# A change to a kernel

A Trainium2 kernel in raw Bass. Each change is traced through the code before it is run; then its result is given, and at the end why.

## The inputs

The reference program's inputs, by name, type and shape:

~~~text
x: float32 [64, 64, 1024]
cond_128: float32 [64, 128]
fside_S_0: float32 [64]
L0_cond_weight: float32 [64, 16, 9]
L0_cond_c_weight: float32 [64, 128]
L0_ffn_kernel: float32 [1024, 1024]
L0_ffn_bias: float32 [1024]
~~~

## The kernel

This version passes the check below.

~~~python
from contextlib import ExitStack
import concourse.bass as bass
from concourse import mybir
ALU = mybir.AluOpType
ACT = mybir.ActivationFunctionType
F32 = mybir.dt.float32
F32R = mybir.dt.float32r
BF16 = mybir.dt.bfloat16
I16 = mybir.dt.int16
AX_X = mybir.AxisListType.X
P = 128
N, C, L = 64, 64, 1024
GROUPS, TAPS, C_DIM = 4, 9, 128
CG = C // GROUPS
Q = P // CG
BLOCKS = L // Q
WIN = BLOCKS + 1
PAD = TAPS // 2
NS = P // CG
TILES = N // NS * GROUPS
F = 1024
HALF = 512
NH = HALF // BLOCKS
JH = HALF // P
TINY = 2.0 ** -126
LAG = (2, 4)
TAIL = LAG[1] + 1
XWIN, XSPLIT, LEVELS, YRING, ORING, RSRING = 4, 3, 6, 5, 5, 8
KB = F // P
K_INT = 4
ACT_K = (1, 3)
DVE_K = (0, 2, 4, 5, 6, 7)
WARM = 2
LAST = TILES - 1
def build(nc, xw, xr, wt, cond_t, cw_t, cond_bias, ker, bias, out):
    with ExitStack() as ctx:
        def sb(name, shape, dt):
            return ctx.enter_context(nc.sbuf_tensor(name, shape, dt))
        def ps(name, shape, dt=F32):
            return ctx.enter_context(nc.psum_tensor(name, shape, dt))
        def sem(name):
            return ctx.enter_context(nc.semaphore(name))
        ident = sb("ident", [P, P], F32)
        ident_b = sb("ident_b", [P, P], BF16)
        ones = sb("ones", [P, P], F32)
        mask = sb("mask", [P, NS], F32)
        same = sb("same", [P, CG], F32)
        same_b = sb("same_b", [P, Q, CG], F32)
        warm = sb("warm", [P, 2], F32)
        select = sb("select", [P, N], F32R)
        w_raw = sb("w_raw", [P, 2, Q, GROUPS, CG], F32)
        w_hi = sb("w_hi", [P, 2, GROUPS, Q, CG], F32R)
        w_lo = sb("w_lo", [P, 2, GROUPS, Q, CG], F32R)
        condt = sb("condt", [C_DIM, N], F32)
        cond2 = sb("cond2", [C_DIM, 2, N], F32)
        cwt = sb("cwt", [C_DIM, C], F32)
        cbias = sb("cbias", [1, C], F32)
        ctx_r = sb("ctx_r", [P, C], F32R)
        ctx2 = sb("ctx2", [P, GROUPS, Q, CG], F32R)
        k_raw = sb("k_raw", [P, KB, Q * P], F32)
        k_max = sb("k_max", [P, KB], F32)
        k_scale = sb("k_scale", [P, KB], F32)
        k_inv = sb("k_inv", [P, KB], F32)
        k_int = sb("k_int", [P, K_INT, Q * P], I16)
        k_scale_b = sb("k_scale_b", [P, F], F32)
        kq = sb("kq", [P, Q, F], BF16)
        b_row = sb("b_row", [P, F], F32)
        b_stat = sb("b_stat", [P, 4], F32)
        b_int = sb("b_int", [P, F], I16)
        bq = sb("bq", [P, F], F32)
        xwin = sb("xwin", [P, XWIN, NS * WIN], F32)
        x_hi = sb("x_hi", [P, XSPLIT, NS, WIN], F32R)
        x_lo = sb("x_lo", [P, XSPLIT, NS, WIN], F32R)
        col_max = sb("col_max", [P, 2, NS, Q], F32)
        scale8 = sb("scale8", [P, 2, NS], F32)
        inv8 = sb("inv8", [P, 2, NS], F32)
        picked = sb("picked", [P, 2, NS], F32)
        row_scale = sb("row_scale", [P, RSRING], F32)
        a_int = sb("a_int", [P, 2, NS * BLOCKS], I16)
        a_t = sb("a_t", [P, LEVELS, Q, NS, CG], BF16)
        y = sb("y", [P, YRING, F], F32)
        y_max = sb("y_max", [P, 2], F32)
        y_scale = sb("y_scale", [P, 2], F32)
        y_inv = sb("y_inv", [P, 2], F32)
        y_int = sb("y_int", [P, 2, F], I16)
        o_sb = sb("o_sb", [P, ORING, F], F32)
        conv_ps = ps("conv_ps", [P, 2, 2, HALF])
        dense_ps = ps("dense_ps", [P, 2, HALF])
        small_ps = ps("small_ps", [P, HALF])
        spread_ps = small_ps[:, 0:NS * Q]
        cmax_ps = small_ps[:, NS * Q:NS * Q + NS]
        rmax_ps = small_ps[:, NS * Q + NS:NS * Q + 2 * NS]
        turn_ps = ps("turn_ps", [P, NS, P], I16)
        s = {name: sem(name) for name in (
            "cond_in", "b_in", "ones_made", "ident_made", "ident_b_made", "warm_made",
            "mask_made", "same_made", "same_b_made", "select_made", "cond_made", "ctx_mm",
            "ctx_rounded", "ctx_made", "w_hi_made", "w_lo_made",
            "k_max_made", "k_scale_made", "k_inv_made", "k_rounded_dve", "k_rounded_act",
            "k_turned", "k_taken", "b_max_made", "b_scale_made", "b_inv_made",
            "b_rounded", "b_made",
            "hi_made", "lo_made", "conv_made", "col_max_made", "col_max_masked",
            "max_spread", "row_max_made", "scale_made", "picked_made", "inv_made", "a_rounded", "a_rounded_dve", "a_turned",
            "a_made", "dense_made0", "dense_made1", "scaled0", "scaled1", "biased0", "biased1",
            "y_max_made", "y_scale_made", "y_inv_made", "y_rounded", "y_dequantised", "o_made", "last_rounded", "last_made")}
        w_in = [sem(f"w_in{i}") for i in range(2)]
        xwin_in = [sem(f"xwin_in{i}") for i in range(XWIN)]
        k_in = [sem(f"k_in{i}") for i in range(KB // 2)]
        x_in = [sem(f"x_in{i}") for i in range(ORING)]
        stored = [sem(f"stored{i}") for i in range(ORING)]
        def conv_cols(at):
            return conv_ps[:, at].rearrange("p h (n b) -> p (h n) b", b=BLOCKS)
        block = ctx.enter_context(nc.Block())
        def wait(eng, name, value):
            if value > 0:
                eng.wait_ge(s[name] if isinstance(name, str) else name, value)
        def there(t):
            return 0 <= t < TILES
        def half(h):
            return slice(h * HALF, (h + 1) * HALF)
        def nth(t, ring):
            return 16 * (t // ring + 1)
        def k_bank(user):
            return dense_ps[:, user % 2 if user < 5 else 1, :]
        K_USERS = (0, 1, 2, 3, "scale0", 4, 5, 6, 7, "scale1")
        def k_taken_of(what):
            return K_USERS.index(what) + 1 if what in K_USERS else 0
        @block.sync
        def _(sp):
            def load_k(pair):
                sp.dma_start(k_raw[:, 2 * pair:2 * pair + 2, :],
                             ker[2 * pair:2 * pair + 2].rearrange("f p d -> p f d")
                             ).then_inc(k_in[pair], 16)
            def load_xwin(t):
                wait(sp, "lo_made", t - XWIN + 1)
                sp.dma_start(xwin[:, t % XWIN, :], xw[t]).then_inc(xwin_in[t % XWIN], 16)
            for ch in range(2):
                sp.dma_start(w_raw[:, ch].rearrange("p q g o -> p (q g o)"), wt[ch]
                             ).then_inc(w_in[ch], 16)
            load_xwin(0)
            load_k(0)
            load_k(1)
            load_xwin(1)
            load_k(2)
            load_k(3)
            load_xwin(2)
            sp.dma_start(b_row[:], bias.partition_broadcast(P)).then_inc(s["b_in"], 16)
            load_xwin(3)
            def load_x(t):
                at = t % ORING
                if t >= ORING:
                    sp.wait_ge(stored[at], nth(t - ORING, ORING))
                sp.dma_start(o_sb[:, at, :], xr[t]).then_inc(x_in[at], 16)
            def store(t):
                sp.wait_ge(s["o_made"], t + 1)
                sp.dma_start(out[t], o_sb[:, t % ORING, :]).then_inc(stored[t % ORING], 16)
            def store_last():
                for h in range(2):
                    sp.wait_ge(s["last_made"], h + 1)
                    sp.dma_start(out[LAST][:, half(h)], o_sb[:, LAST % ORING, half(h)]
                                 ).then_inc(stored[LAST % ORING], 16)
            for k in range(1, TILES + TAIL + 1):
                if XWIN <= k + XWIN - 1 < TILES:
                    load_xwin(k + XWIN - 1)
                if there(k - TAIL + 2):
                    load_x(k - TAIL + 2)
                if 0 <= k - TAIL - 1 < LAST:
                    store(k - TAIL - 1)
            store_last()
            for at in range(ORING):
                sp.wait_ge(stored[at], nth(LAST - (LAST - at) % ORING, ORING)
                           + 16 * (at == LAST % ORING))
        @block.gpsimd
        def _(pool):
            pool.memset(ones[:], 1.0).then_inc(s["ones_made"], 1)
            pool.wait_ge(s["ones_made"], 1)
            pool.affine_select(out=ident[:], in_=ones[:], compare_op=ALU.is_equal, fill=0.0,
                               base=0, pattern=[[-1, P]], channel_multiplier=1
                               ).then_inc(s["ident_made"], 1)
            def split_w(ch):
                pool.wait_ge(s["w_hi_made"], ch + 1)
                pool.tensor_tensor(w_lo[:, ch], w_raw[:, ch].rearrange("p q g o -> p g q o"),
                                   w_hi[:, ch].bitcast(F32), ALU.subtract
                                   ).then_inc(s["w_lo_made"], 1)
            def split(t):
                wait(pool, "hi_made", t + 1)
                wait(pool, "conv_made", t - XSPLIT + 1)
                at = t % XSPLIT
                pool.tensor_tensor(x_lo[:, at].rearrange("p n b -> p (n b)"),
                                   xwin[:, t % XWIN, :],
                                   x_hi[:, at].bitcast(F32).rearrange("p n b -> p (n b)"),
                                   ALU.subtract).then_inc(s["lo_made"], 1)
            def add_x(t):
                at = t % ORING
                wait(pool, "y_dequantised", t + 1)
                pool.wait_ge(x_in[at], nth(t, ORING))
                pool.tensor_tensor(o_sb[:, at, :], y[:, t % YRING, :], o_sb[:, at, :], ALU.add
                                   ).then_inc(s["o_made"], 1)
            for ch in range(2):
                split_w(ch)
            for t in range(2):
                split(t)
            for k in range(TILES + TAIL):
                if there(k + 2):
                    split(k + 2)
                if 0 <= k - TAIL < LAST:
                    add_x(k - TAIL)
        @block.scalar
        def _(act):
            act.dma_start(condt[:], cond_t).then_inc(s["cond_in"], 16)
            act.dma_start(cwt[:], cw_t).then_inc(s["cond_in"], 16)
            act.dma_start(cbias[:], cond_bias.unsqueeze(0)).then_inc(s["cond_in"], 16)
            act.wait_ge(s["ones_made"], 1)
            act.activation(warm[:], ones[:, 0:2], ACT.Copy, scale=ones[:, 2:3]
                           ).then_inc(s["warm_made"], 1)
            act.wait_ge(s["ident_made"], 1)
            act.copy(ident_b[:], ident[:]).then_inc(s["ident_b_made"], 1)
            for part in range(2):
                rows = slice(part * N, (part + 1) * N)
                act.copy(select[rows, :], ident[rows, rows]).then_inc(s["select_made"], 1)
            act.wait_ge(s["cond_in"], 48)
            act.copy(cond2[:], condt[:].unsqueeze(1).to_broadcast([C_DIM, 2, N])
                     ).then_inc(s["cond_made"], 1)
            for ch in range(2):
                act.wait_ge(w_in[ch], 16)
                act.copy(w_hi[:, ch], w_raw[:, ch].rearrange("p q g o -> p g q o")
                         ).then_inc(s["w_hi_made"], 1)
            def round_x(t):
                wait(act, xwin_in[t % XWIN], nth(t, XWIN))
                wait(act, "conv_made", t - XSPLIT + 1)
                wait(act, "lo_made", t - XSPLIT + 1)
                act.copy(x_hi[:, t % XSPLIT].rearrange("p n b -> p (n b)"),
                         xwin[:, t % XWIN, :]).then_inc(s["hi_made"], 1)
            def k_round(fb):
                act.wait_ge(s["k_inv_made"], fb // 2 + 1)
                act.activation(k_int[:, fb % K_INT], k_raw[:, fb, :], ACT.Copy,
                               scale=k_inv[:, fb:fb + 1]).then_inc(s["k_rounded_act"], 1)
            def k_take(user):
                act.wait_ge(s["k_turned"], user + 1)
                what = K_USERS[user]
                if what in ("scale0", "scale1"):
                    ins = act.copy(k_scale_b[:, half(int(what[-1]))], k_bank(user))
                else:
                    ins = act.copy(kq[:, :, what * P:(what + 1) * P],
                                   k_bank(user).bitcast(I16).rearrange("b (q f) -> b q f", q=Q))
                ins.then_inc(s["k_taken"], 1)
            def bias_levels():
                act.wait_ge(s["b_inv_made"], 1)
                act.activation(b_int[:], b_row[:], ACT.Copy, scale=b_stat[:, 2:3]
                               ).then_inc(s["b_rounded"], 1)
                act.wait_ge(s["b_rounded"], 1)
                act.activation(bq[:], b_int[:], ACT.Copy, scale=b_stat[:, 1:2]
                               ).then_inc(s["b_made"], 1)
            def take_levels(t):
                wait(act, "a_turned", t + 1)
                wait(act, "dense_made0", t - LEVELS + 1)
                wait(act, "dense_made1", t - LEVELS + 1)
                act.copy(a_t[:, t % LEVELS].rearrange("b q j o -> b j q o"),
                         turn_ps[:].rearrange("b j (q o) -> b j q o", q=Q)
                         ).then_inc(s["a_made"], 1)
            def round_levels(t):
                at = t % 2
                wait(act, "inv_made", t + 1)
                wait(act, "a_turned", t - 1)
                for n in range(NS // 2, NS):
                    ins = act.activation(a_int[:, at, n * BLOCKS:(n + 1) * BLOCKS],
                                         conv_cols(at)[:, n, :], ACT.Copy,
                                         scale=inv8[:, at, n:n + 1])
                ins.then_inc(s["a_rounded"], 1)
            def quantise(t):
                wait(act, "y_inv_made", t + 1)
                wait(act, "y_dequantised", t - 1)
                act.activation(y_int[:, t % 2], y[:, t % YRING, :], ACT.Copy,
                               scale=y_inv[:, t % 2:t % 2 + 1]).then_inc(s["y_rounded"], 1)
                wait(act, "y_rounded", t + 1)
                act.activation(y[:, t % YRING, :], y_int[:, t % 2], ACT.Copy,
                               scale=y_scale[:, t % 2:t % 2 + 1]).then_inc(s["y_dequantised"], 1)
            def quantise_last():
                at = LAST % 2
                wait(act, "y_inv_made", LAST + 1)
                wait(act, "y_dequantised", LAST - 1)
                for h in range(2):
                    act.activation(y_int[:, at, half(h)], y[:, LAST % YRING, half(h)], ACT.Copy,
                                   scale=y_inv[:, at:at + 1]).then_inc(s["last_rounded"], 1)
            round_x(0)
            k_round(1)
            k_take(0)
            k_take(1)
            round_x(1)
            for k in range(TILES + TAIL - 1):
                if k == 2:
                    take_levels(1)
                    k_take(5)
                    k_take(6)
                    round_x(4)
                    bias_levels()
                elif k == 3:
                    k_take(7)
                    k_take(8)
                    take_levels(2)
                    round_x(5)
                else:
                    if k == 4:
                        k_take(9)
                    if there(k - 1):
                        take_levels(k - 1)
                    if there(k + 2):
                        round_x(k + 2)
                if k == 0:
                    k_round(3)
                    k_take(2)
                    k_take(3)
                    k_take(4)
                if there(k - TAIL):
                    quantise(k - TAIL)
                if there(k):
                    round_levels(k)
            quantise_last()
        @block.tensor
        def _(pe):
            def warm_up():
                for i in range(WARM):
                    pe.matmul(dense_ps[:, 1, :].rearrange("p (i f) -> p i f", f=P), ident[:],
                              ident[:].unsqueeze(1).to_broadcast([P, JH, P]),
                              start=True, stop=True)
            pe.wait_ge(s["ident_made"], 1)
            warm_up()
            pe.wait_ge(s["cond_made"], 1)
            pe.matmul(small_ps[:, 0:C], cond2[:].rearrange("d p n -> d (p n)"), cwt[:],
                      start=True, stop=False)
            pe.matmul(small_ps[:, 0:C], ones[0:1, :], cbias[:], start=False, stop=True
                      ).then_inc(s["ctx_mm"], 1)
            warm_up()
            def conv(t):
                at, g, n0 = t % 2, t % GROUPS, t // GROUPS * NS
                x_at = t % XSPLIT
                wait(pe, "a_rounded_dve", t - 1)
                wait(pe, "a_rounded", t - 1)
                wait(pe, "hi_made", t + 1)
                for hs in range(2):
                    ns = slice(n0 + hs * NH, n0 + (hs + 1) * NH)
                    mm = pe.matmul(
                        conv_ps[:, at, hs, :].rearrange("p (n b) -> p n b", n=NH),
                        ctx2[:, g].rearrange("k q o -> k (q o)"),
                        select[:, ns].unsqueeze(2).to_broadcast([P, NH, BLOCKS]),
                        start=True, stop=False, skip_group_check=True)
                for x, w in ((x_hi, w_hi), (x_hi, w_lo), (x_lo, w_hi)):
                    if x is x_lo:
                        wait(pe, "lo_made", t + 1)
                    for ch in range(2):
                        for hs in range(2):
                            mm = pe.matmul(
                                conv_ps[:, at, hs, :].rearrange("p (n b) -> p n b", n=NH),
                                w[:, ch, g].rearrange("p q o -> p (q o)"),
                                x[:, x_at, hs * NH:(hs + 1) * NH, ch:ch + BLOCKS],
                                start=False, stop=False, skip_group_check=True)
                mm.then_inc(s["conv_made"], 1)
            def spread_max(t):
                wait(pe, "col_max_masked", t + 1)
                if t == 0:
                    pe.wait_ge(s["same_b_made"], 1)
                pe.matmul(spread_ps, same_b[:].rearrange("p q o -> p (q o)"),
                          col_max[:, t % 2].rearrange("p n q -> p (n q)"),
                          start=True, stop=True).then_inc(s["max_spread"], 1)
            def turn_levels(t):
                wait(pe, "a_rounded_dve", t + 1)
                wait(pe, "a_rounded", t + 1)
                wait(pe, "a_made", t)
                for j in range(NS):
                    mm = pe.transpose(turn_ps[:, j, :].bitcast(BF16),
                                      a_int[:, t % 2, j * BLOCKS:(j + 1) * BLOCKS].bitcast(BF16),
                                      ident_b[:])
                mm.then_inc(s["a_turned"], 1)
            def dense(t, h):
                wait(pe, "a_made", t + 1)
                wait(pe, f"biased{h}", t)
                if t == 0:
                    pe.wait_ge(s["k_taken"], k_taken_of(f"scale{h}"))
                for q in range(Q):
                    mm = pe.matmul(dense_ps[:, h, :],
                                   a_t[:, t % LEVELS, q].rearrange("b j o -> b (j o)"),
                                   kq[:, q, half(h)], start=(q == 0), stop=(q == Q - 1))
                mm.then_inc(s[f"dense_made{h}"], 1)
            def k_turn(user):
                wait(pe, "k_taken", user if user > 5 else user - 1)
                what = K_USERS[user]
                if what in ("scale0", "scale1"):
                    h = int(what[-1])
                    pe.wait_ge(s["k_inv_made"], 2 * (h + 1))
                    for j in range(JH):
                        f = h * JH + j
                        mm = pe.matmul(k_bank(user)[:, j * P:(j + 1) * P],
                                       k_scale[:, f:f + 1].to_broadcast([P, P]), ident[:],
                                       start=True, stop=True)
                else:
                    if what in ACT_K:
                        pe.wait_ge(s["k_rounded_act"], ACT_K.index(what) + 1)
                    else:
                        pe.wait_ge(s["k_rounded_dve"], DVE_K.index(what) + 1)
                    for q in range(Q):
                        mm = pe.transpose(
                            k_bank(user).bitcast(BF16)[:, q * P:(q + 1) * P],
                            k_int[:, what % K_INT, q * P:(q + 1) * P].bitcast(BF16), ident_b[:])
                mm.then_inc(s["k_turned"], 1)
            pe.wait_ge(s["ident_b_made"], 1)
            pe.wait_ge(s["w_lo_made"], 2)
            pe.wait_ge(s["select_made"], 2)
            pe.wait_ge(s["ctx_made"], 2)
            def k_turns(first, last):
                for user in range(first, last + 1):
                    k_turn(user)
            for k in range(TILES + LAG[1]):
                if k == 4:
                    k_turn(9)
                if there(k):
                    conv(k)
                if k == 0:
                    k_turns(0, 1)
                if k == 1:
                    k_turns(2, 4)
                if k == 3:
                    k_turns(7, 8)
                if k in (2, 3, TILES):
                    dense(k - LAG[0], 0)
                    if k == TILES:
                        dense(k - LAG[1], 1)
                    turn_levels(k - 1)
                    if k == 2:
                        k_turns(5, 6)
                    if there(k):
                        spread_max(k)
                elif k == 1:
                    spread_max(k)
                    turn_levels(k - 1)
                else:
                    if there(k - 1):
                        turn_levels(k - 1)
                    if there(k - LAG[0]):
                        dense(k - LAG[0], 0)
                    if there(k):
                        spread_max(k)
                    if there(k - LAG[1]):
                        dense(k - LAG[1], 1)
        @block.vector
        def _(dve):
            dve.wait_ge(s["ident_made"], 1)
            dve.tensor_reduce(mask[:], ident[:].rearrange("p (q o) -> p q o", q=Q), AX_X, ALU.add
                              ).then_inc(s["mask_made"], 1)
            dve.tensor_reduce(same[:], ident[:].rearrange("p (q o) -> p o q", q=Q), AX_X, ALU.add
                              ).then_inc(s["same_made"], 1)
            dve.wait_ge(s["same_made"], 1)
            dve.tensor_copy(same_b[:], same[:].unsqueeze(1).to_broadcast([P, Q, CG])
                            ).then_inc(s["same_b_made"], 1)
            dve.wait_ge(s["ctx_mm"], 1)
            dve.tensor_copy(ctx_r[:], small_ps[:, 0:C]).then_inc(s["ctx_rounded"], 1)
            dve.wait_ge(s["ctx_rounded"], 1)
            dve.tensor_copy(ctx2[0:N], ctx_r[0:N].bitcast(F32).rearrange("k (g o) -> k g o", g=GROUPS)
                            .unsqueeze(2).to_broadcast([N, GROUPS, Q, CG])
                            ).then_inc(s["ctx_made"], 1)
            dve.tensor_tensor(
                ctx2[N:P],
                small_ps[N:P, 0:C].rearrange("k (g o) -> k g o", g=GROUPS)
                .unsqueeze(2).to_broadcast([N, GROUPS, Q, CG]),
                ctx_r[N:P].bitcast(F32).rearrange("k (g o) -> k g o", g=GROUPS)
                .unsqueeze(2).to_broadcast([N, GROUPS, Q, CG]), ALU.subtract
                ).then_inc(s["ctx_made"], 1)
            def k_levels(pair):
                fs = slice(2 * pair, 2 * pair + 2)
                dve.wait_ge(k_in[pair], 16)
                dve.tensor_reduce(k_max[:, fs], k_raw[:, fs, :], AX_X, ALU.max,
                                  apply_absolute_value=True).then_inc(s["k_max_made"], 1)
                dve.wait_ge(s["k_max_made"], pair + 1)
                dve.tensor_scalar(k_scale[:, fs], k_max[:, fs], 1.0 / 127, TINY, ALU.mult,
                                  ALU.max).then_inc(s["k_scale_made"], 1)
                dve.wait_ge(s["k_scale_made"], pair + 1)
                dve.reciprocal(k_inv[:, fs], k_scale[:, fs]).then_inc(s["k_inv_made"], 1)
                dve.wait_ge(s["k_inv_made"], pair + 1)
                for fb in (2 * pair, 2 * pair + 1):
                    if fb in DVE_K:
                        wait(dve, "k_taken", k_taken_of(fb - K_INT))
                        dve.tensor_scalar(k_int[:, fb % K_INT], k_raw[:, fb, :],
                                          k_inv[:, fb:fb + 1], None, ALU.mult
                                          ).then_inc(s["k_rounded_dve"], 1)
            def bias_scale():
                dve.wait_ge(s["b_in"], 16)
                dve.tensor_reduce(b_stat[:, 0:1], b_row[:], AX_X, ALU.max,
                                  apply_absolute_value=True).then_inc(s["b_max_made"], 1)
                dve.wait_ge(s["b_max_made"], 1)
                dve.tensor_scalar(b_stat[:, 1:2], b_stat[:, 0:1], 1.0 / 32767, TINY, ALU.mult,
                                  ALU.max).then_inc(s["b_scale_made"], 1)
                dve.wait_ge(s["b_scale_made"], 1)
                dve.reciprocal(b_stat[:, 2:3], b_stat[:, 1:2]).then_inc(s["b_inv_made"], 1)
            def scale_half(t, h):
                wait(dve, f"dense_made{h}", t + 1)
                dve.scalar_tensor_tensor(out=dense_ps[:, h, :], in0=dense_ps[:, h, :],
                                         scalar=row_scale[:, t % RSRING:t % RSRING + 1],
                                         in1=k_scale_b[:, half(h)],
                                         op0=ALU.mult, op1=ALU.mult).then_inc(s[f"scaled{h}"], 1)
            def add_bias(t, h):
                wait(dve, f"scaled{h}", t + 1)
                wait(dve, "b_made", 1)
                wait(dve, "o_made", t - YRING + 1)
                dve.tensor_tensor(y[:, t % YRING, half(h)], dense_ps[:, h, :], bq[:, half(h)],
                                  ALU.add).then_inc(s[f"biased{h}"], 1)
            def column_max(t):
                wait(dve, "conv_made", t + 1)
                dve.tensor_reduce(cmax_ps,
                                  conv_ps[:, t % 2].rearrange("p h (n b) -> p (h n) b", b=BLOCKS),
                                  AX_X, ALU.max, apply_absolute_value=True
                                  ).then_inc(s["col_max_made"], 1)
                wait(dve, "col_max_made", t + 1)
                wait(dve, "max_spread", t - 1)
                if t == 0:
                    dve.wait_ge(s["mask_made"], 1)
                dve.tensor_tensor(col_max[:, t % 2], cmax_ps.unsqueeze(2).to_broadcast([P, NS, Q]),
                                  mask[:].unsqueeze(1).to_broadcast([P, NS, Q]), ALU.mult
                                  ).then_inc(s["col_max_masked"], 1)
            def levels(t):
                at, r_at = t % 2, t % RSRING
                wait(dve, "max_spread", t + 1)
                dve.tensor_reduce(rmax_ps, spread_ps.rearrange("p (n q) -> p n q", q=Q),
                                  AX_X, ALU.max).then_inc(s["row_max_made"], 1)
                wait(dve, "row_max_made", t + 1)
                dve.tensor_scalar(scale8[:, at], rmax_ps, 1.0 / 127, TINY, ALU.mult,
                                  ALU.max).then_inc(s["scale_made"], 1)
                wait(dve, "scaled1", t - RSRING + 1)
                dve.tensor_tensor_reduce(out=picked[:, at], in0=rmax_ps, in1=mask[:],
                                         scale=1.0 / 127, scalar=0.0, op0=ALU.mult, op1=ALU.add,
                                         accum_out=row_scale[:, r_at:r_at + 1]
                                         ).then_inc(s["picked_made"], 1)
                wait(dve, "scale_made", t + 1)
                dve.reciprocal(inv8[:, at], scale8[:, at]).then_inc(s["inv_made"], 1)
                wait(dve, "inv_made", t + 1)
                wait(dve, "a_turned", t - 1)
                half_n = NS // 2
                dve.tensor_tensor(a_int[:, at, 0:HALF].rearrange("p (n b) -> p n b", b=BLOCKS),
                                  conv_cols(at)[:, 0:half_n, :],
                                  inv8[:, at, 0:half_n].unsqueeze(2)
                                  .to_broadcast([P, half_n, BLOCKS]), ALU.mult
                                  ).then_inc(s["a_rounded_dve"], 1)
            def out_scale(t):
                at = slice(t % 2, t % 2 + 1)
                wait(dve, "biased0", t + 1)
                wait(dve, "biased1", t + 1)
                dve.tensor_reduce(y_max[:, at], y[:, t % YRING, :], AX_X, ALU.max,
                                  apply_absolute_value=True).then_inc(s["y_max_made"], 1)
                wait(dve, "y_max_made", t + 1)
                wait(dve, "y_dequantised", t - 1)
                dve.tensor_scalar(y_scale[:, at], y_max[:, at], 1.0 / 127, TINY, ALU.mult,
                                  ALU.max).then_inc(s["y_scale_made"], 1)
                wait(dve, "y_scale_made", t + 1)
                dve.reciprocal(y_inv[:, at], y_scale[:, at]).then_inc(s["y_inv_made"], 1)
            def add_x_last():
                at, o_at = LAST % 2, LAST % ORING
                dve.wait_ge(x_in[o_at], nth(LAST, ORING))
                for h in range(2):
                    dve.wait_ge(s["last_rounded"], h + 1)
                    dve.scalar_tensor_tensor(out=o_sb[:, o_at, half(h)], in0=y_int[:, at, half(h)],
                                             scalar=y_scale[:, at:at + 1],
                                             in1=o_sb[:, o_at, half(h)],
                                             op0=ALU.mult, op1=ALU.add
                                             ).then_inc(s["last_made"], 1)
            k_levels(0)
            for k in range(TILES + TAIL):
                if there(k):
                    column_max(k)
                if k < 3:
                    k_levels(1 + k)
                if there(k - TAIL):
                    out_scale(k - TAIL)
                if there(k - LAG[0]):
                    scale_half(k - LAG[0], 0)
                if there(k):
                    levels(k)
                if k == 1:
                    bias_scale()
                if there(k - LAG[0]):
                    add_bias(k - LAG[0], 0)
                if there(k - LAG[1]):
                    scale_half(k - LAG[1], 1)
                    add_bias(k - LAG[1], 1)
            add_x_last()
def kernel(x, cond_128, fside_S_0, L0_cond_weight, L0_cond_c_weight, L0_ffn_kernel, L0_ffn_bias):
    import numpy as np
    import concourse.bacc as bacc
    from concourse.bass_utils import run_bass_kernel_spmd
    x = np.asarray(x).reshape(N // NS, NS, GROUPS, CG, L)
    padded = np.pad(x, ((0, 0),) * 4 + ((PAD, PAD),))
    windows = padded.reshape(N // NS, NS, GROUPS, CG, WIN, Q)[..., ::-1].transpose(0, 2, 5, 3, 1, 4)
    taps = np.asarray(L0_cond_weight).reshape(GROUPS, CG, CG, TAPS)[..., ::-1].transpose(2, 3, 0, 1)
    taps = np.pad(taps.reshape(CG, TAPS, C), ((0, 0), (Q - 1, Q - 1), (0, 0)))
    toeplitz = np.stack([np.stack([taps[:, Q * (1 - ch) + u:Q * (1 - ch) + u + Q]
                                   for u in range(Q)]) for ch in range(2)])
    turned = np.asarray(L0_ffn_kernel).reshape(P, Q, KB, P).transpose(2, 3, 1, 0)
    arrays = {
        "x_windows": windows.reshape(TILES, P, NS * WIN),
        "x_rows": x.transpose(0, 2, 1, 3, 4).reshape(TILES, P, L),
        "taps": toeplitz.reshape(2, P, Q * C),
        "cond_t": np.asarray(cond_128).T,
        "c_weight_t": np.asarray(L0_cond_c_weight).T,
        "cond_bias": np.asarray(fside_S_0),
        "ffn_kernel": turned.reshape(KB, P, Q * P),
        "ffn_bias": np.asarray(L0_ffn_bias),
    }
    arrays = {k: np.ascontiguousarray(v) for k, v in arrays.items()}
    nc = bacc.Bacc("TRN2", target_bir_lowering=False, num_devices=1)
    args = [nc.dram_tensor(k, v.shape, mybir.dt.from_np(v.dtype), kind="ExternalInput").ap()
            for k, v in arrays.items()]
    out = nc.dram_tensor("out", (TILES, P, F), F32, kind="ExternalOutput").ap()
    build(nc, *args, out)
    got = run_bass_kernel_spmd(nc, [arrays], core_ids=[0]).results[0]["out"]
    return np.ascontiguousarray(got.reshape(N // NS, GROUPS, NS, CG, F).transpose(0, 2, 1, 3, 4)
                                ).reshape(N, C, F)
~~~

## The check

Each version is built for the chip and then run in the instruction-level simulator with its race detector on. The run must end, and the outputs must be finite and agree with the reference within bounds. A version can fail by a data race, a semaphore race, a deadlock, NaN or inf, wrong values, a read of memory that it has not written, or a refusal by the build. The simulator fills memory that was never written with NaN and refuses most reads of bytes that still belong to an earlier tile.

## Change 1, to the kernel above

~~~diff
--- before.py
+++ after.py
@@ -23,9 +23,8 @@
 NH = HALF // BLOCKS
 JH = HALF // P
 TINY = 2.0 ** -126
-LAG = (2, 4)
-TAIL = LAG[1] + 1
-XWIN, XSPLIT, LEVELS, YRING, ORING, RSRING = 4, 3, 6, 5, 5, 8
+LAG, LATE, CATCH_UP = 2, 4, (12, 20)
+XWIN, XSPLIT, LEVELS, YRING, ORING, RSRING = 4, 3, 6, 5, 6, 8
 KB = F // P
 K_INT = 4
 ACT_K = (1, 3)
@@ -58,15 +57,15 @@
         ctx_r = sb("ctx_r", [P, C], F32R)
         ctx2 = sb("ctx2", [P, GROUPS, Q, CG], F32R)
         k_raw = sb("k_raw", [P, KB, Q * P], F32)
-        k_max = sb("k_max", [P, KB], F32)
         k_scale = sb("k_scale", [P, KB], F32)
         k_inv = sb("k_inv", [P, KB], F32)
         k_int = sb("k_int", [P, K_INT, Q * P], I16)
         k_scale_b = sb("k_scale_b", [P, F], F32)
         kq = sb("kq", [P, Q, F], BF16)
-        b_row = sb("b_row", [P, F], F32)
-        b_stat = sb("b_stat", [P, 4], F32)
-        b_int = sb("b_int", [P, F], I16)
+        b_row = sb("b_row", [1, F], F32)
+        b_stat = sb("b_stat", [1, 4], F32)
+        b_int = sb("b_int", [1, F], I16)
+        bq_row = sb("bq_row", [1, F], F32)
         bq = sb("bq", [P, F], F32)
         xwin = sb("xwin", [P, XWIN, NS * WIN], F32)
         x_hi = sb("x_hi", [P, XSPLIT, NS, WIN], F32R)
@@ -80,6 +79,7 @@
         a_t = sb("a_t", [P, LEVELS, Q, NS, CG], BF16)
         y = sb("y", [P, YRING, F], F32)
         y_max = sb("y_max", [P, 2], F32)
+        last_max = sb("last_max", [P, 2], F32)
         y_scale = sb("y_scale", [P, 2], F32)
         y_inv = sb("y_inv", [P, 2], F32)
         y_int = sb("y_int", [P, 2, F], I16)
@@ -90,6 +90,7 @@
         spread_ps = small_ps[:, 0:NS * Q]
         cmax_ps = small_ps[:, NS * Q:NS * Q + NS]
         rmax_ps = small_ps[:, NS * Q + NS:NS * Q + 2 * NS]
+        k_max = small_ps[:, HALF // 2:HALF // 2 + KB]
         turn_ps = ps("turn_ps", [P, NS, P], I16)
         s = {name: sem(name) for name in (
             "cond_in", "b_in", "ones_made", "ident_made", "ident_b_made", "warm_made",
@@ -97,11 +98,11 @@
             "ctx_rounded", "ctx_made", "w_hi_made", "w_lo_made",
             "k_max_made", "k_scale_made", "k_inv_made", "k_rounded_dve", "k_rounded_act",
             "k_turned", "k_taken", "b_max_made", "b_scale_made", "b_inv_made",
-            "b_rounded", "b_made",
+            "b_rounded", "b_row_made", "b_spread", "b_made",
             "hi_made", "lo_made", "conv_made", "col_max_made", "col_max_masked",
             "max_spread", "row_max_made", "scale_made", "picked_made", "inv_made", "a_rounded", "a_rounded_dve", "a_turned",
             "a_made", "dense_made0", "dense_made1", "scaled0", "scaled1", "biased0", "biased1",
-            "y_max_made", "y_scale_made", "y_inv_made", "y_rounded", "y_dequantised", "o_made", "last_rounded", "last_made")}
+            "y_max_made", "y_scale_made", "y_inv_made", "y_rounded", "y_dequantised", "o_made", "last_max", "last_rounded", "last_made")}
         w_in = [sem(f"w_in{i}") for i in range(2)]
         xwin_in = [sem(f"xwin_in{i}") for i in range(XWIN)]
         k_in = [sem(f"k_in{i}") for i in range(KB // 2)]
@@ -115,6 +116,13 @@
                 eng.wait_ge(s[name] if isinstance(name, str) else name, value)
         def there(t):
             return 0 <= t < TILES
+        def second_step(t):
+            return t + LATE - sum(t >= t0 for t0 in CATCH_UP)
+        def seconds(k):
+            return [t for t in range(TILES) if second_step(t) == k]
+        def outs(k):
+            return seconds(k - 1)
+        STEPS = second_step(LAST) + 2
         def half(h):
             return slice(h * HALF, (h + 1) * HALF)
         def nth(t, ring):
@@ -138,12 +146,11 @@
                              ).then_inc(w_in[ch], 16)
             load_xwin(0)
             load_k(0)
+            load_xwin(1)
             load_k(1)
-            load_xwin(1)
             load_k(2)
+            load_xwin(2)
             load_k(3)
-            load_xwin(2)
-            sp.dma_start(b_row[:], bias.partition_broadcast(P)).then_inc(s["b_in"], 16)
             load_xwin(3)
             def load_x(t):
                 at = t % ORING
@@ -158,13 +165,14 @@
                     sp.wait_ge(s["last_made"], h + 1)
                     sp.dma_start(out[LAST][:, half(h)], o_sb[:, LAST % ORING, half(h)]
                                  ).then_inc(stored[LAST % ORING], 16)
-            for k in range(1, TILES + TAIL + 1):
+            for k in range(1, STEPS + 1):
                 if XWIN <= k + XWIN - 1 < TILES:
                     load_xwin(k + XWIN - 1)
-                if there(k - TAIL + 2):
-                    load_x(k - TAIL + 2)
-                if 0 <= k - TAIL - 1 < LAST:
-                    store(k - TAIL - 1)
+                if there(k - 1):
+                    load_x(k - 1)
+                for t in outs(k - 1):
+                    if t != LAST:
+                        store(t)
             store_last()
             for at in range(ORING):
                 sp.wait_ge(stored[at], nth(LAST - (LAST - at) % ORING, ORING)
@@ -199,16 +207,18 @@
                 split_w(ch)
             for t in range(2):
                 split(t)
-            for k in range(TILES + TAIL):
+            for k in range(STEPS):
                 if there(k + 2):
                     split(k + 2)
-                if 0 <= k - TAIL < LAST:
-                    add_x(k - TAIL)
+                for t in outs(k):
+                    if t != LAST:
+                        add_x(t)
         @block.scalar
         def _(act):
             act.dma_start(condt[:], cond_t).then_inc(s["cond_in"], 16)
             act.dma_start(cwt[:], cw_t).then_inc(s["cond_in"], 16)
             act.dma_start(cbias[:], cond_bias.unsqueeze(0)).then_inc(s["cond_in"], 16)
+            act.dma_start(b_row[:], bias.unsqueeze(0)).then_inc(s["b_in"], 16)
             act.wait_ge(s["ones_made"], 1)
             act.activation(warm[:], ones[:, 0:2], ACT.Copy, scale=ones[:, 2:3]
                            ).then_inc(s["warm_made"], 1)
@@ -248,8 +258,12 @@
                 act.activation(b_int[:], b_row[:], ACT.Copy, scale=b_stat[:, 2:3]
                                ).then_inc(s["b_rounded"], 1)
                 act.wait_ge(s["b_rounded"], 1)
-                act.activation(bq[:], b_int[:], ACT.Copy, scale=b_stat[:, 1:2]
-                               ).then_inc(s["b_made"], 1)
+                act.activation(bq_row[:], b_int[:], ACT.Copy, scale=b_stat[:, 1:2]
+                               ).then_inc(s["b_row_made"], 1)
+            def bias_take(h):
+                act.wait_ge(s["b_spread"], h + 1)
+                act.copy(bq[:, half(h)], turn_ps[:].rearrange("b j p -> b (j p)").bitcast(F32)
+                         ).then_inc(s["b_made"], 1)
             def take_levels(t):
                 wait(act, "a_turned", t + 1)
                 wait(act, "dense_made0", t - LEVELS + 1)
@@ -282,21 +296,32 @@
                     act.activation(y_int[:, at, half(h)], y[:, LAST % YRING, half(h)], ACT.Copy,
                                    scale=y_inv[:, at:at + 1]).then_inc(s["last_rounded"], 1)
             round_x(0)
+            bias_levels()
+            round_x(1)
             k_round(1)
+            bias_take(0)
             k_take(0)
             k_take(1)
-            round_x(1)
-            for k in range(TILES + TAIL - 1):
-                if k == 2:
+            bias_take(1)
+            for k in range(STEPS - 1):
+                if k == 0:
+                    round_x(2)
+                elif k == 1:
+                    take_levels(0)
+                    k_round(3)
+                    k_take(2)
+                    k_take(3)
+                    k_take(4)
+                    round_x(3)
+                elif k == 2:
                     take_levels(1)
                     k_take(5)
                     k_take(6)
                     round_x(4)
-                    bias_levels()
                 elif k == 3:
                     k_take(7)
+                    take_levels(2)
                     k_take(8)
-                    take_levels(2)
                     round_x(5)
                 else:
                     if k == 4:
@@ -305,13 +330,8 @@
                         take_levels(k - 1)
                     if there(k + 2):
                         round_x(k + 2)
-                if k == 0:
-                    k_round(3)
-                    k_take(2)
-                    k_take(3)
-                    k_take(4)
-                if there(k - TAIL):
-                    quantise(k - TAIL)
+                for t in outs(k):
+                    quantise(t)
                 if there(k):
                     round_levels(k)
             quantise_last()
@@ -365,6 +385,8 @@
                 wait(pe, "a_rounded_dve", t + 1)
                 wait(pe, "a_rounded", t + 1)
                 wait(pe, "a_made", t)
+                if t == 0:
+                    pe.wait_ge(s["b_made"], 2)
                 for j in range(NS):
                     mm = pe.transpose(turn_ps[:, j, :].bitcast(BF16),
                                       a_int[:, t % 2, j * BLOCKS:(j + 1) * BLOCKS].bitcast(BF16),
@@ -405,41 +427,54 @@
             pe.wait_ge(s["w_lo_made"], 2)
             pe.wait_ge(s["select_made"], 2)
             pe.wait_ge(s["ctx_made"], 2)
+            def bias_spread(h):
+                pe.wait_ge(s["b_row_made"], 1)
+                wait(pe, "b_made", h)
+                pe.matmul(turn_ps[:].rearrange("b j p -> b (j p)").bitcast(F32), ones[0:1, :],
+                          bq_row[:, half(h)], start=True, stop=True).then_inc(s["b_spread"], 1)
             def k_turns(first, last):
                 for user in range(first, last + 1):
                     k_turn(user)
-            for k in range(TILES + LAG[1]):
+            for k in range(STEPS - 1):
+                again = seconds(k)
                 if k == 4:
                     k_turn(9)
+                if len(again) == 2:
+                    dense(again[0], 1)
                 if there(k):
                     conv(k)
                 if k == 0:
+                    bias_spread(0)
                     k_turns(0, 1)
-                if k == 1:
+                    bias_spread(1)
+                    spread_max(k)
+                elif k == 1:
+                    turn_levels(0)
                     k_turns(2, 4)
-                if k == 3:
-                    k_turns(7, 8)
-                if k in (2, 3, TILES):
-                    dense(k - LAG[0], 0)
-                    if k == TILES:
-                        dense(k - LAG[1], 1)
-                    turn_levels(k - 1)
-                    if k == 2:
-                        k_turns(5, 6)
+                    spread_max(k)
+                elif k == 2:
+                    dense(0, 0)
+                    turn_levels(1)
+                    k_turn(5)
+                    spread_max(k)
+                    k_turn(6)
+                elif k == 3:
+                    k_turn(7)
+                    dense(1, 0)
+                    turn_levels(2)
+                    k_turn(8)
+                    spread_max(k)
+                else:
+                    if there(k - 1) and k < TILES:
+                        turn_levels(k - 1)
+                    if there(k - LAG):
+                        dense(k - LAG, 0)
                     if there(k):
                         spread_max(k)
-                elif k == 1:
-                    spread_max(k)
-                    turn_levels(k - 1)
-                else:
-                    if there(k - 1):
+                    if again:
+                        dense(again[-1], 1)
+                    if k == TILES:
                         turn_levels(k - 1)
-                    if there(k - LAG[0]):
-                        dense(k - LAG[0], 0)
-                    if there(k):
-                        spread_max(k)
-                    if there(k - LAG[1]):
-                        dense(k - LAG[1], 1)
         @block.vector
         def _(dve):
             dve.wait_ge(s["ident_made"], 1)
@@ -463,11 +498,13 @@
                 ctx_r[N:P].bitcast(F32).rearrange("k (g o) -> k g o", g=GROUPS)
                 .unsqueeze(2).to_broadcast([N, GROUPS, Q, CG]), ALU.subtract
                 ).then_inc(s["ctx_made"], 1)
-            def k_levels(pair):
+            def k_maxima(pair):
                 fs = slice(2 * pair, 2 * pair + 2)
                 dve.wait_ge(k_in[pair], 16)
                 dve.tensor_reduce(k_max[:, fs], k_raw[:, fs, :], AX_X, ALU.max,
                                   apply_absolute_value=True).then_inc(s["k_max_made"], 1)
+            def k_levels(pair):
+                fs = slice(2 * pair, 2 * pair + 2)
                 dve.wait_ge(s["k_max_made"], pair + 1)
                 dve.tensor_scalar(k_scale[:, fs], k_max[:, fs], 1.0 / 127, TINY, ALU.mult,
                                   ALU.max).then_inc(s["k_scale_made"], 1)
@@ -497,7 +534,7 @@
                                          op0=ALU.mult, op1=ALU.mult).then_inc(s[f"scaled{h}"], 1)
             def add_bias(t, h):
                 wait(dve, f"scaled{h}", t + 1)
-                wait(dve, "b_made", 1)
+                wait(dve, "b_made", 2)
                 wait(dve, "o_made", t - YRING + 1)
                 dve.tensor_tensor(y[:, t % YRING, half(h)], dense_ps[:, h, :], bq[:, half(h)],
                                   ALU.add).then_inc(s[f"biased{h}"], 1)
@@ -559,25 +596,51 @@
                                              in1=o_sb[:, o_at, half(h)],
                                              op0=ALU.mult, op1=ALU.add
                                              ).then_inc(s["last_made"], 1)
+            def scale_last():
+                at = slice(LAST % 2, LAST % 2 + 1)
+                dve.wait_ge(s["last_max"], 2)
+                dve.tensor_reduce(y_max[:, at], last_max[:], AX_X, ALU.max
+                                  ).then_inc(s["y_max_made"], 1)
+                dve.wait_ge(s["y_max_made"], LAST + 1)
+                wait(dve, "y_dequantised", LAST - 1)
+                dve.tensor_scalar(y_scale[:, at], y_max[:, at], 1.0 / 127, TINY, ALU.mult,
+                                  ALU.max).then_inc(s["y_scale_made"], 1)
+                dve.wait_ge(s["y_scale_made"], LAST + 1)
+                dve.reciprocal(y_inv[:, at], y_scale[:, at]).then_inc(s["y_inv_made"], 1)
+            def maximum_last(h):
+                wait(dve, f"biased{h}", LAST + 1)
+                dve.tensor_reduce(last_max[:, h:h + 1], y[:, LAST % YRING, half(h)], AX_X, ALU.max,
+                                  apply_absolute_value=True).then_inc(s["last_max"], 1)
+            bias_scale()
+            k_maxima(0)
             k_levels(0)
-            for k in range(TILES + TAIL):
+            for k in range(STEPS):
+                again = seconds(k)
+                if len(again) == 2:
+                    scale_half(again[0], 1)
+                    add_bias(again[0], 1)
                 if there(k):
                     column_max(k)
                 if k < 3:
-                    k_levels(1 + k)
-                if there(k - TAIL):
-                    out_scale(k - TAIL)
-                if there(k - LAG[0]):
-                    scale_half(k - LAG[0], 0)
+                    k_maxima(k + 1)
+                for t in outs(k):
+                    if t != LAST:
+                        out_scale(t)
+                if there(k - LAG):
+                    scale_half(k - LAG, 0)
                 if there(k):
                     levels(k)
-                if k == 1:
-                    bias_scale()
-                if there(k - LAG[0]):
-                    add_bias(k - LAG[0], 0)
-                if there(k - LAG[1]):
-                    scale_half(k - LAG[1], 1)
-                    add_bias(k - LAG[1], 1)
+                if k < 3:
+                    k_levels(k + 1)
+                if there(k - LAG):
+                    add_bias(k - LAG, 0)
+                if k - LAG == LAST:
+                    maximum_last(0)
+                if again:
+                    scale_half(again[-1], 1)
+                    add_bias(again[-1], 1)
+            maximum_last(1)
+            scale_last()
             add_x_last()
 def kernel(x, cond_128, fside_S_0, L0_cond_weight, L0_cond_c_weight, L0_ffn_kernel, L0_ffn_bias):
     import numpy as np
~~~

### Trace

1. The diff in order.
 - Constants: `LAG, LATE, CATCH_UP = 2, 4, (12, 20)`, and ORING goes 5 to 6.
 - `k_max` moves from SBUF to `small_ps[:, 256:264]`. `b_row`, `b_stat`, `b_int` shrink to one partition; `bq_row` and `last_max` are new.
 - Semaphores `b_row_made`, `b_spread`, `last_max` are new.
 - `second_step`, `seconds`, `outs`, `STEPS` replace TAIL.
 - Sync: load order, `load_x(k - 1)`, stores by `outs`. The bias load moves to the ACT queue.
 - ACT: `bias_take` reads `turn_ps`; the take order changes.
 - PE: `bias_spread` writes `turn_ps`; step order changes; `turn_levels(0)` waits on `b_made`.
 - DVE: `k_maxima` split off; `scale_last`, `maximum_last`; catch-up steps.

2. Schedule numbers. TILES = 64//8*4 = 32, LAST = 31. `second_step`: t=0..11 gives t+4 (4..15), t=12 gives 15, t=13..19 gives 16..22, t=20 gives 22, t=31 gives 33. So `seconds(15)` = [11,12], `seconds(22)` = [19,20], and STEPS = 35. `outs(k)` = `seconds(k-1)`, so `outs(16)` = [11,12] and `outs(34)` = [31]. PE runs k = 0..33, ACT 0..33, DVE 0..34. ACT's `quantise` covers `outs(33)` = [30]; tile 31 goes to `quantise_last`. Every tile is covered once.

3. Bias path. `bias_scale` on DVE waits b_in 16, then works on `b_stat` [1,4]. ACT `bias_levels` uses `scale=b_stat[:, 2:3]`, [1,1] against a one-partition input: legal. `bq_row` is F32 and `ones[0:1,:]` is F32, K=1, M=128, N=512 into `turn_ps`. Size of `turn_ps`: 8*128*2 = 2048 bytes, one bank, bitcast to 512 F32. The shape [128,512] matches the F32 output. Is a value level*scale preserved by the fp32 matmul by one? The passing kernel broadcasts scales the same way with identity, and its `cond_bias` uses ones by a row; fp32 product by one is exact or nearly so.

4. Is the `turn_ps` hand-over ordered? PE `bias_spread(0)` waits b_row_made; `bias_take(0)` waits b_spread 1; `bias_spread(1)` waits b_made 1; `bias_take(1)` waits b_spread 2; `turn_levels(0)` waits b_made 2. ACT later takes after `a_turned`. Every pair is closed.

5. Startup ring for deadlock. ACT: round_x(0), bias_levels (b_inv_made, from DVE's `bias_scale`, reached after ctx_made), round_x(1), k_round(1) (k_inv_made 1), bias_take(0), k_take(0), k_take(1), bias_take(1). PE: conv(0), bias_spread(0), k_turns(0,1), bias_spread(1) (needs b_made 1, before k_take(0)), spread_max(0). k_turn(0) needs k_rounded_dve 1, from k_levels(0), which waits nothing on PE. k_turn(1) waits k_rounded_act 1 and k_taken 0. DVE needs ctx_mm, which needs ACT's cond_made, issued before round_x. `conv(0)` waits lo_made 1: pool needs hi_made 1 and w_lo. No circle. ACT's k=0: round_x(2), which has no lower-ring wait, then round_levels(0) needs inv_made 1.

6. DVE k=0: column_max(0), k_maxima(1), levels(0) (max_spread 1: PE spread after bias_spread(1) after bias_take(0)), k_levels(1). That rounds fb 2, k_taken_of(-2) = 0. PE k=1: conv(1), needs hi_made 2, and a_rounded_dve 0; turn_levels(0) needs a_rounded 1 and a_rounded_dve 1, both issued at k=0; then k_turns(2,4): k_turn(2) needs k_taken 1, k_rounded_dve 2 (k_levels(1), DVE k=0). k_turn(3) needs k_rounded_act 2: ACT k=1 take_levels(0), k_round(3) with k_inv_made 2. k_turn(4), scale0, needs k_inv_made 4? `2 * (h + 1)` = 2 for h=0. Fine. Then spread_max(1). ACT at k=1 then needs k_take(2..4), round_x(3) (conv_made 1), round_levels(1) with inv_made 2.

7. DVE k=1: column_max(1), k_maxima(2), levels(1) (max_spread 2; `a_turned` 0), k_levels(2): fb 4 waits k_taken_of(0)=1, fb 5 waits k_taken_of(1)=2. PE k=2: conv(2) needs a_rounded 1; dense(0,0) needs a_made 1 and k_taken 5, ACT's k_take(4) at k=1. It reads kq half 0, users 0-3. turn_levels(1), k_turn(5) (kernel 4), bank `user < 5 else 1`: bank 1; waits k_taken 4. spread_max(2), k_turn(6) waits k_taken 6. ACT k=2: take_levels(1), k_take(5), k_take(6), round_x(4). No circle.
 DVE k=2: column_max(2), k_maxima(3), scale_half(0,0), levels(2), k_levels(3): fb 6 waits k_taken_of(2)=3, fb 7 waits 4; add_bias(0,0).

8. PE k=3: conv(3), k_turn(7) (kernel 6; k_rounded_dve 5: order 0,2,4,5,6,7, index 4, +1), dense(1,0) waits biased0 1, turn_levels(2), k_turn(8) waits k_taken 8, spread_max(3). ACT k=3: k_take(7), take_levels(2), k_take(8). turn_levels(2) needs a_rounded 3 from ACT k=2's round_levels(2), which needs inv_made 3, needing max_spread 3 before k_turn(6); ACT k_take(6) waits PE k_turn(6), after spread_max(2). ACT round_levels(2) follows k_take(6): fine. k=4: k_turn(9) needs k_inv_made 4, k_taken 9. dense(0,1) at k=4 waits k_taken 10, issued by ACT at k=4 first. Bank 1 users 5-9 are serialised by k_taken.

9. Does the move of `k_max` into `small_ps` collide? The bank is written by PE (`spread_ps`, columns 0-63) and by DVE. DVE's `k_maxima` writes columns 256-263 while PE might be writing `spread_max` in the same bank. The Trainium skill says that two engines on one bank and quadrant at once raise a collision, even at disjoint columns.
 - k_maxima(0): before it DVE waited ctx_mm; PE's next `small_ps` write is spread_max(0), which waits col_max_masked 1, later on DVE. But DVE's wait chain completes k_max reads (k_levels(0)) before column_max(0); engine FIFO with k_max_made waited. The read by k_scale completes before k_inv (k_scale_made waited). Closed.
 - k_maxima(1), at k=0, is issued after column_max(0) has incremented col_max_masked to 1. That increment satisfies spread_max(0)'s `wait(pe, "col_max_masked", t + 1)`. DVE's next instruction is `tensor_reduce(k_max[:, 2:4], ...)`, guarded only by `k_in[1]`. PE may meanwhile run spread_max(0). Nothing orders the two.

10. Can another wait separate them at k=0? PE's spread_max(0) comes after bias_spread(1) and waits same_b_made and col_max_masked 1. bias_spread(1) waits b_made 1, k_turn(0) waits k_rounded_dve 1, k_turn(1) waits k_rounded_act 1; none depends on k_max_made 2. DVE's wait for max_spread 1 sits in levels(0), after k_maxima(1). So the PE write and the DVE write of the same bank, quadrants 0-3, are unordered. The reduce spans 2*Q*P = 2*8*128 = 2048 inputs at 1x, about 2 microseconds, an ample window. At k=1 and k=2 the same pattern recurs: k_maxima(2) after col_max_masked 2, k_maxima(3) after 3.

11. Did the earlier version have that overlap? There `k_levels(1+k)` stood in the same place, but `k_max` was SBUF and touched no PSUM bank. DVE's own `cmax_ps` write and read come before the spread, as `col_max_masked` follows both; `rmax_ps` comes after `max_spread`. The old `small_ps` use was fully alternating; the new access breaks it. Also `first_mm` clears only bits, so bytes of k_max survive: values would not be lost on a clean schedule.

12. Remaining places. Catch-up: k=15, dense(11,1) comes first on PE and waits biased1 11; dense(12,1) waits biased1 12, given by DVE at the head of k=15, before column_max(15): no circle. YRING: y slot t+5 is written at k=t+7, after o_made t+1, whose add is at k=t+5. LEVELS 6: tile t+6 taken at k=t+7, dense1 at t+4. RSRING 8 covers. `last_max` writes then reads wait 2. `load_x(t)` at step t+1 waits stored t-6, issued at step k=t-6+6 = t, earlier in the queue. turn_levels(31) at k=32 is last, and dense(31,0) at 33.

13. Weighing. Startup, rings and tail close. The one open access is `k_max` in `small_ps`: a DVE write with PE's `spread_max` into the same bank, at disjoint columns, so the bytes do not conflict, but the bank does. The check counts such a conflict if the detector works by bank, as the skill's rule does; the forecast is a PSUM bank race between `k_maxima(1)` and `spread_max(0)`.

Verdict before the run: it fails with a data race (chance of passing: 17 in 100).

### Result

The version failed with a data race.

~~~text
PsumBankConflict: PSUM bank conflict (core 0): PE WRITE(small_ps) and the earlier DVE WRITE(small_ps) both use PSUM bank 6, partitions 0-31, and nothing orders them: the earlier instruction is DVE instruction #16 and engine PE is only synchronized with DVE instructions through #15.
Prior Instruction I-2848 : DVE TensorReduce wait:S[k_in1]>=16 out=[dt.float32@small_ps_set+258:[[512, 128], [1, 2]]] in=[dt.float32@k_raw_set+2048:[[8192, 128], [1024, 2], [1, 1024]]] op=AluOpType.max axis=AxisListType.X apply_absolute_value=True  update:S[k_max_made]++1
Current Instruction I-1133 :  PE Matmult wait:S[same_b_made]>=1 out=[dt.float32@small_ps_set:[[512, 128], [1, 64]]] in=[dt.float32@col_max_set:[[128, 128], [1, 64]], dt.float32@same_b_set:[[128, 128], [1, 128]]] start_tensor_calc=True stop_tensor_calc=True tile_size=(128, 128) tile_position=(0, 0)  update:S[max_spread]++1
~~~

## Trying a fix

Step 9 found it: DVE instruction #16 (I-2848) is `k_maxima(1)`, I-1133 is `spread_max(0)`, in bank 6; PE is synchronized only through #15. `k_max` needs storage outside that bank. SBUF cures all three pairs at the one faulty line, without holding PE for `k_in`.

~~~diff
--- before.py
+++ after.py
@@ -91,5 +91,5 @@
         cmax_ps = small_ps[:, NS * Q:NS * Q + NS]
         rmax_ps = small_ps[:, NS * Q + NS:NS * Q + 2 * NS]
-        k_max = small_ps[:, HALF // 2:HALF // 2 + KB]
+        k_max = sb("k_max", [P, KB], F32)
         turn_ps = ps("turn_ps", [P, NS, P], I16)
         s = {name: sem(name) for name in (
~~~

With `k_max` in SBUF, `k_maxima` and `k_levels` touch no PSUM bank, so `spread_max` meets only `cmax_ps` and `rmax_ps`, ordered by `col_max_masked` and `max_spread`. The split and the catch-up steps stay. The tensor adds 32 bytes per partition to a sum of roughly 200 KiB, under the limit. The remaining risk is a second fault in the later steps that this message hid; rings and waits recounted show none. Chance of passing: 88 in 100.

The patched version passed the check.

The run bears out `k_max` as the fault and the new tensor as fitting; it is no chip run, and the other hunks were not tested alone. The patch cures the fault, giving up only the PSUM place. Another cure, not run: `spread_max(t)` could wait, for t < 3, on `k_max_made` t + 2. "meets only `cmax_ps` and `rmax_ps`" is false: DVE also reads `spread_ps` and, earlier, `small_ps[:, 0:C]`, both ordered.

## Why change 1 failed

The deciding rule is in the PSUM page of the Trainium skill: two engines may not use one bank and quadrant at once, even at disjoint columns. Before the change `k_max` lay in SBUF, so the reduces could follow the release of `spread_max` unordered.

On a chip. The skill page says such a collision raises `PSUM_COLLISION` and that the vector write is mostly dropped, which here would corrupt kernel scales; whether the two overlap in time was not run.

The trace in hindsight. The forecast was right. Steps 9 and 10 decided it, and they hold. Step 13's condition, "if the detector works by bank", is settled: it reports the bank at disjoint columns. The repeats that step 10 gives for k = 1 and k = 2 follow from the code but are not named by the message. The patched version leaves the bias path, catch-up steps and rings untouched and passes, so in the simulator their doubts close.

To carry over. When a small buffer moves from SBUF into spare columns of a PSUM bank that another engine reads or writes, check each access to it against that engine's accesses to the whole bank and quadrant. Look especially at instructions issued after the increment that releases the other engine.
